# A change to a kernel

A Trainium2 kernel in raw Bass. Each change is traced through the code before it is run; then its result is given, and at the end why.

## The inputs

The reference program's inputs, by name, type and shape:

~~~text
x: float32 [4, 256, 256]
ctx_2048: float32 [4, 1601, 256]
pos_BxS2: int32 [4, 1601]
itok_BxS_4096_4607: int32 [4, 256]
mask_BxS2_bk0: bool [4, 1601]
L0_attn_qn_g: float32 [256]
L0_attn_qn_b: float32 [256]
L0_attn_kvn_g: float32 [256]
L0_attn_kvn_b: float32 [256]
L0_attn_Wq: float32 [256, 256]
L0_attn_bq: float32 [256]
L0_attn_Wkv: float32 [256, 512]
L0_attn_bkv: float32 [512]
L0_attn_Wo: float32 [256, 256]
L0_attn_bo: float32 [256]
L0_attn_ln_g: float32 [16]
L0_attn_ln_b: float32 [16]
L0_ffn_w_fc: float32 [1024, 256]
L0_ffn_w_proj: float32 [256, 1024]
L1_attn_norm_scale: float32 [256]
L1_attn_conv_w: float32 [256, 1, 4]
L1_attn_conv_b: float32 [256]
L1_attn_in_proj_w: float32 [768, 256]
L1_attn_dt_bias: float32 [256]
L1_attn_head_mix: float32 [16, 16]
L1_attn_out_proj_w: float32 [256, 256]
L1_xattn_Wq: float32 [2048, 256]
L1_xattn_Wk: float32 [512, 256]
L1_xattn_Wv: float32 [512, 256]
L1_xattn_Wo: float32 [256, 2048]
L1_xattn_q_norm_w: float32 [128]
L1_xattn_k_norm_w: float32 [128]
L1_ffn_w_gate: float32 [256, 8]
L1_ffn_wi_0: float32 [8, 256, 128]
L1_ffn_wi_1: float32 [8, 256, 128]
L1_ffn_wo: float32 [8, 128, 256]
~~~

## The kernel

This version passes the check below. Parts that the changes do not touch are left out, as marked.

~~~python
import math
from contextlib import ExitStack
import numpy as np
import concourse.bass as bass
from concourse import mybir
ALU = mybir.AluOpType
ACT = mybir.ActivationFunctionType
F32 = mybir.dt.float32
BF16 = mybir.dt.bfloat16
F16 = mybir.dt.float16
I32 = mybir.dt.int32
U32 = mybir.dt.uint32
U8 = mybir.dt.uint8
AX_X = mybir.AxisListType.X
P = 128
BATCH, SEQ, DM = 4, 256, 256
QT = SEQ // P
TILES = BATCH * QT
TOK = BATCH * SEQ
DC = DM // P
CTX = 1601
HEADS = 16
HD0 = DM // HEADS
FF = 4 * DM
FC = FF // P
MASKED = -1.0e30
class Stage:
    def __init__(self, nc, name):
        self.nc, self.name, self.ctx, self.numbers = nc, name, ExitStack(), []
# ... lines 30 to 36 left out
    def sb(self, name, shape, dt=F32):
        return self.ctx.enter_context(self.nc.sbuf_tensor(f"{self.name}_{name}", shape, dt))
    def banks(self):
        return self.ctx.enter_context(self.nc.psum_tensor(f"{self.name}_banks", [P, 8, 512], F32))
    def sem(self, name):
        s = self.ctx.enter_context(self.nc.semaphore(f"{self.name}_{name}"))
        self.numbers.append(s.num)
        return s
# ... lines 45 to 55 left out
    def link(ins):
        done[0] += 1
        ins.then_inc(sem, 1)
        engine.wait_ge(sem, done[0])
# ... lines 60 to 62 left out
        last = nc.vector.bn_stats(stats[:, t, :], x[:, t, :])
    link(last)
    for t in range(TILES):
        last = nc.vector.bn_aggr(mean_var[:, t, :], stats[:, t, :])
# ... lines 67 to 71 left out
def self_attention(nc, x, const, w):
    with Stage(nc, "self") as st:
        sb, sem = st.sb, st.sem
        ps = st.banks()
# ... lines 76 to 106 left out
        mx = sb("mx", [P, 4, 4])
        inv = sb("inv", [P, TILES, HEADS])
        p_t = sb("p_t", [P, 2, 8, P])
        att = sb("att", [P, TILES, DM])
        att_t = qin_t
        loaded, bias_added = sem("weights_loaded"), sem("bias_added")
        dve_step, rs_ready, rs_done = sem("dve_step"), sem("rs_ready"), sem("rs_done")
        xn_ready, xt_ready, qin_ready, kvin_ready = sem("xn_ready"), sem("xt_ready"), sem("qin_ready"), sem("kvin_ready")
# ... lines 115 to 117 left out
        scores_ready, scores_taken, mx_ready, sm_lowered, probs_ready = (sem(n) for n in ("scores_ready", "scores_taken", "mx_ready", "sm_lowered", "probs_ready"))
        probs_t, pt_ready, att_ready = sem("probs_t"), sem("pt_ready"), sem("att_ready")
        att_tr, attt_ready, out_ready, out_taken = sem("att_tr"), sem("attt_ready"), sem("out_ready"), sem("out_taken")
        pv_done, zeroed = sem("pv_done"), sem("zeroed")
# ... lines 122 to 125 left out
        with nc.Block() as block:
            @block.sync
            def _(sp):
# ... lines 129 to 144 left out
                ):
                    sp.dma_start(dst, src).then_inc(loaded, 16)
            @block.gpsimd
            def _(gp):
                nc.gpsimd.memset(v[:, :, :, HD0:HD0 + 1], 1.0)
                nc.gpsimd.memset(k_own[:], 0.0).then_inc(zeroed, 1)
                gp.wait_ge(xn_ready, TILES)
                gp.wait_ge(loaded, 16 * 17)
                nc.gpsimd.tensor_tensor(x[:], x[:], bcast(b_o[:], 1, TILES), ALU.add).then_inc(bias_added, 1)
                for t in range(TILES):
                    gp.wait_ge(centred, t + 1)
                    nc.gpsimd.tensor_tensor(gained[:, t % 2], gained[:, t % 2], bcast(hinv[:, t % 2, :], 2, HD0), ALU.mult).then_inc(divided, 1)
                    gp.wait_ge(divided, t + 1)
                    if t >= 2:
                        gp.wait_ge(padded_t, t - 1)
                    nc.gpsimd.tensor_tensor(padded[:, t % 2, :, 0:HD0], gained[:, t % 2], bcast(ln_b[:], 1, 2 * HEADS),
                                            ALU.add).then_inc(padded_ready, 1)
                for j in range(JOBS):
                    nk, m = keys(j), j % 4
                    gp.wait_ge(mx_ready, j + 1)
                    nc.gpsimd.tensor_tensor(sm[:, m, :, 0:nk], sm[:, m, :, 0:nk], bcast(mx[:, m, :], 2, nk),
                                            ALU.subtract).then_inc(sm_lowered, 1)
            @block.vector
            def _(ve):
# ... lines 169 to 183 left out
                for t in range(TILES):
                    nc.vector.tensor_scalar(xn[:, t, :], x[:, t, :], mean_var[:, t, 0:1], rs[:, 2, t:t + 1],
                                            ALU.subtract, ALU.mult).then_inc(xn_ready, 1)
                ve.wait_ge(loaded, 16 * 17)
                for b in range(BATCH):
                    ve.wait_ge(xt_ready, b + 1)
# ... lines 190 to 226 left out
                def normalise(t):
                    ve.wait_ge(pv_done, GROUPS * (t + 1))
# ... lines 229 to 232 left out
                for j in range(JOBS):
                    nk, k, m = keys(j), j % 2, j % 4
                    ve.wait_ge(scores_ready, j + 1)
                    if j >= 4:
                        ve.wait_ge(probs_t, j - 3)
                    ins = nc.vector.tensor_tensor(sm[:, m, :, 0:nk],
                                                  ps[:, 4 + 2 * k:6 + 2 * k, :].rearrange("p a (h n) -> p (a h) n", h=2)[:, :, 0:nk],
                                                  bcast(causal[:, SEQ - nk:SEQ], 1, 4), ALU.add)
                    ins.then_inc(scores_taken, 1)
                    ve.wait_ge(scores_taken, j + 1)
                    nc.vector.tensor_reduce(mx[:, m, :], sm[:, m, :, 0:nk], AX_X, ALU.max).then_inc(mx_ready, 1)
# ... lines 244 to 252 left out
            def _(ac):
# ... lines 254 to 256 left out
                ac.wait_ge(loaded, 16 * 17)
                for b in range(BATCH):
                    ac.wait_ge(kvin_ready, b + 1)
                    for c in range(DC):
                        last = nc.scalar.activation(qin_t[:, c, b * SEQ:(b + 1) * SEQ], ps[:, b, c * SEQ:(c + 1) * SEQ],
                                                    ACT.Identity, bias=gains[:, 1, c:c + 1], scale=gains[:, 0, c:c + 1])
                    last.then_inc(qin_ready, 1)
                ac.wait_ge(zeroed, 1)
# ... lines 265 to 268 left out
                for t in range(TILES):
# ... lines 270 to 273 left out
                    nc.scalar.copy(q_t[:, :, t * P:(t + 1) * P], bank[:, 0])
                    for i in range(4):
                        rows = slice(32 * i, 32 * i + 32)
                        last = nc.scalar.copy(k_own[rows, :, i, t * P:(t + 1) * P], bank[rows, 1])
                    last.then_inc(qkt_ready, 1)
                def copy_pt(j):
                    ac.wait_ge(probs_t, j + 1)
                    if j >= 2:
                        ac.wait_ge(pv_done, j - 1)
                    n = 4 * keys(j) // P
                    nc.scalar.copy(p_t[:, j % 2, 0:n, :],
                                   ps[:, 0:2, :].rearrange("p a (g n) -> p (a g) n", g=4)[:, 0:n, :]).then_inc(pt_ready, 1)
                for j in range(JOBS):
                    m, nk = j % 4, keys(j)
                    ac.wait_ge(sm_lowered, j + 1)
                    nc.scalar.activation(sm[:, m, :, 0:nk], sm[:, m, :, 0:nk], ACT.Exp, scale=float(HD0) ** -0.5).then_inc(probs_ready, 1)
# ... lines 290 to 292 left out
                for b in range(BATCH):
                    ac.wait_ge(att_tr, b + 1)
                    nc.scalar.copy(att_t[:, :, b * SEQ:(b + 1) * SEQ],
                                   ps[:, b, :].rearrange("p (c n) -> p c n", c=DC)).then_inc(attt_ready, 1)
            @block.tensor
            def _(pe):
                for b in range(BATCH):
                    pe.wait_ge(xn_ready, 2 * b + 2)
                    for c in range(DC):
                        for q in range(QT):
                            last = nc.tensor.transpose(ps[:, b, c * SEQ + q * P:c * SEQ + (q + 1) * P],
                                                       xn[:, b * QT + q, c * P:(c + 1) * P], const["ident"][:])
                    last.then_inc(xt_ready, 1)
                def project(t):
# ... lines 307 to 310 left out
                    tok = slice(t * P, (t + 1) * P)
                    for dst, src, wt in ((ps[:, 4 + t % 2, 0:DM], qin_t, w_qk[:, :, 0:DM]),
                                         (ps[:, 4 + t % 2, DM:2 * DM], kvin_t, w_qk[:, :, DM:2 * DM]),
                                         (ps[:, 6 + t % 2, 0:DM], kvin_t, w_v)):
                        for c in range(DC):
                            last = nc.tensor.matmul(dst, src[:, c, tok], wt[:, c, :], start=(c == 0), stop=(c == DC - 1))
# ... lines 317 to 335 left out
                def score(j):
# ... lines 337 to 339 left out
                    for half_group in range(2):
                        keep = slice(2 * half_group, 2 * half_group + 2)
                        last = nc.tensor.matmul(
                            ps[:, 4 + 2 * (j % 2) + half_group, :].rearrange("p (h n) -> p h n", h=2)[:, :, 0:nk],
                            q_t[:, g, t * P:(t + 1) * P],
                            k_own[:, g, keep, t // QT * SEQ:t // QT * SEQ + nk], start=True, stop=True)
                    last.then_inc(scores_ready, 1)
                def turn_probs(j):
                    n = keys(j) // P
                    pe.wait_ge(probs_ready, j + 1)
                    if j >= 1:
                        pe.wait_ge(pt_ready, j)
# ... lines 352 to 357 left out
                def weigh(j):
                    t, g, n = j // GROUPS, j % GROUPS, keys(j) // P
                    pe.wait_ge(pt_ready, j + 1)
                    if g == 0 and t >= 2:
                        pe.wait_ge(att_ready, t - 1)
                    for i in range(4):
                        h = 4 * g + i
                        for c in range(n):
                            last = nc.tensor.matmul(ps[:, 2 + t % 2, h * (HD0 + 1):(h + 1) * (HD0 + 1)], p_t[:, j % 2, i * n + c, :],
                                                    v[:, t // QT * QT + c, h, :],
                                                    start=(c == 0), stop=(c == n - 1))
                    last.then_inc(pv_done, 1)
                pe.wait_ge(qkv_taken, TILES)
                score(0)
                score(1)
                for j in range(JOBS):
                    if j + 2 < JOBS:
                        score(j + 2)
                    turn_probs(j)
                    if j >= 1:
                        weigh(j - 1)
                weigh(JOBS - 1)
                for b in range(BATCH):
                    pe.wait_ge(att_ready, TILES)
                    for c in range(DC):
                        for q in range(QT):
                            last = nc.tensor.transpose(ps[:, b, c * SEQ + q * P:c * SEQ + (q + 1) * P],
                                                       att[:, b * QT + q, c * P:(c + 1) * P], const["ident"][:])
                    last.then_inc(att_tr, 1)
                for t in range(TILES):
                    pe.wait_ge(attt_ready, t // QT + 1)
                    if t >= 4:
                        pe.wait_ge(out_taken, t - 3)
                    for c in range(DC):
                        last = nc.tensor.matmul(ps[:, 4 + t % 4, 0:DM], att_t[:, c, t * P:(t + 1) * P], w_o[:, c, :],
                                                start=(c == 0), stop=(c == DC - 1))
                    last.then_inc(out_ready, 1)
CTX_FULL = CTX // P
CTX_REST = CTX - CTX_FULL * P
CTX_TILES = CTX_FULL + 1
def memory_attention(nc, x, const, a):
# ... lines 399 to 449 stand in the diff
                row_stats(nc, link, x, stats, mean_var)
                nc.vector.tensor_scalar(rs[:, 0, :], mean_var[:, :, 1], 1e-5, None, ALU.add).then_inc(rs_ready, 1)
                ve.wait_ge(rs_done, 2)
# ... lines 453 to 497 stand in the diff
                    pe.wait_ge(xn_ready, 2 * b + 2)
                    for c in range(DC):
                        for q in range(QT):
# ... lines 501 to 540 stand in the diff
                    pe.wait_ge(probs_ready, t + 1)
                    turn(t, 0)
                    turn(t, 1)
                    if t + 1 < TILES:
                        score(t + 1)
                    read(t, 0)
                    turn(t, 2)
                    read(t, 1)
                    turn(t, 3)
                    read(t, 2)
                    read(t, 3)
def ternary_ffn(nc, x, const, a):
    with Stage(nc, "ffn") as st:
        sb, sem = st.sb, st.sem
        ps = st.banks()
        CLIP = 128.0 - 1e-6
        raw = [sb("raw_fc", [P, DC, FF]), sb("raw_proj", [P, FC, DM])]
        tern = [sb("tern_fc", [P, DC, FF], F16), sb("tern_proj", [P, FC, DM], F16)]
        below = sb("below", [P, DC * FF], F16)
        ones = sb("ones", [P, P])
        size = sb("size", [P, 2])
        mean_size = sb("mean_size", [P, 2])
        per_size = sb("per_size", [P, 2])
        stats = sb("stats", [P, TILES, 6])
        mean_var = sb("mean_var", [P, TILES, 2])
        rs = sb("rs", [P, 6, TILES])
        half = sb("half", [P, TILES])
        rows = sb("rows", [P, TILES, DM])
        top = sb("top", [P, 3, TILES])
        rows_hi = sb("rows_hi", [P, DC, TOK], F16)
        rows_lo = sb("rows_lo", [P, DC, TOK], F16)
        h = sb("h", [P, 2, FF])
# ... lines 573 to 578 left out
        loaded = sem("weights_loaded")
# ... lines 580 to 584 left out
        down_ready, added = sem("down_ready"), sem("added")
        with nc.Block() as block:
            @block.sync
            def _(sp):
                sp.dma_start(raw[0][:], a["L0_ffn_w_fc"].rearrange("(c p) n -> p c n", p=P)).then_inc(loaded, 16)
                sp.dma_start(raw[1][:], a["L0_ffn_w_proj"].rearrange("(c p) n -> p c n", p=P)).then_inc(loaded, 16)
            @block.gpsimd
            def _(gp):
                nc.gpsimd.memset(half[:], -0.5)
                nc.gpsimd.memset(ones[:], 1.0).then_inc(ones_ready, 1)
                gp.wait_ge(ones_ready, 1)
                for i in range(2):
                    gp.wait_ge(rs_ready, i + 1)
                    nc.gpsimd.tensor_tensor(rs[:, 2 * i + 1, :], rs[:, 2 * i, :], half[:], ALU.pow).then_inc(rs_done, 1)
                for t in range(TILES):
                    gp.wait_ge(hvar_ready, t + 1)
                    nc.gpsimd.tensor_tensor(hvar[:, 1, t:t + 1], hvar[:, 0, t:t + 1], half[:, 0:1], ALU.pow).then_inc(hvar_done, 1)
            @block.vector
            def _(ve):
# ... lines 604 to 610 left out
                ve.wait_ge(loaded, 32)
                nc.vector.tensor_reduce(size[:, 0:1], raw[0][:].rearrange("p c n -> p (c n)"), AX_X, ALU.add, apply_absolute_value=True)
                nc.vector.tensor_reduce(size[:, 1:2], raw[1][:].rearrange("p c n -> p (c n)"), AX_X, ALU.add,
# ... lines 614 to 616 left out
                def clip(dst, src, marks, t):
                    link(nc.vector.tensor_reduce(marks[:, 0, t:t + 1], src, AX_X, ALU.max, apply_absolute_value=True))
# ... lines 619 to 623 left out
                def rest(b):
                    ve.wait_ge(hi_ready, b + 1)
                    tok = slice(b * SEQ, (b + 1) * SEQ)
                    nc.vector.tensor_tensor(rows_lo[:, :, tok], ps[:, b % 2, :].rearrange("p (c n) -> p c n", c=DC),
                                            rows_hi[:, :, tok], ALU.subtract).then_inc(lo_ready, 1)
                for t in range(TILES):
                    link(nc.vector.tensor_scalar(rows[:, t, :], x[:, t, :], mean_var[:, t, 0:1], rs[:, 4, t:t + 1],
                                                 ALU.subtract, ALU.mult))
                    clip(rows[:, t, :], rows[:, t, :], top, t).then_inc(rows_ready, 1)
                    if t % 2 == 1 and t > 2:
                        rest(t // 2 - 1)
                rest(BATCH - 1)
# ... lines 636 to 639 left out
                for i in range(2):
                    flat = [r[:].rearrange("p c n -> p (c n)") for r in (raw[i], tern[i])]
                    nc.vector.tensor_scalar(below[:], flat[0], per_size[:, i:i + 1], -0.5, ALU.mult, ALU.is_lt)
                    link(nc.vector.tensor_scalar(flat[1], flat[0], per_size[:, i:i + 1], 0.5, ALU.mult, ALU.is_gt))
                    ins = nc.vector.tensor_tensor(flat[1], flat[1], below[:], ALU.subtract)
                    ins.then_inc(tern_ready, 1)
                    ve.wait_ge(tern_ready, i + 1)
                def quantise(t):
# ... lines 648 to 655 left out
                    link(nc.vector.tensor_scalar(hb, hb, hmv[:, t, 0:1], hvar[:, 1, t:t + 1], ALU.subtract, ALU.mult))
                    clip(hb, hb, htop, t).then_inc(h_clipped, 1)
                def h_rest(t):
                    ve.wait_ge(hhi_ready, t + 1)
                    nc.vector.tensor_tensor(h_lo[:, t % 2], ps[:, 4:6, :].rearrange("p a (c n) -> p (a c) n", n=P),
                                            h_hi[:, t % 2], ALU.subtract).then_inc(hlo_ready, 1)
                def add(t):
                    ve.wait_ge(down_ready, t + 1)
                    nc.vector.scalar_tensor_tensor(x[:, t, :], ps[:, 6 + t % 2, 0:DM], mean_size[:, 1:2], x[:, t, :],
                                                   ALU.mult, ALU.add).then_inc(added, 1)
# ... lines 666 to 675 left out
            def _(ac):
                for b in range(BATCH):
                    ac.wait_ge(rows_t, b + 1)
                    nc.scalar.copy(rows_hi[:, :, b * SEQ:(b + 1) * SEQ],
                                   ps[:, b % 2, :].rearrange("p (c n) -> p c n", c=DC)).then_inc(hi_ready, 1)
                def gelu(t):
# ... lines 682 to 684 left out
                    nc.scalar.activation(h[:, t % 2, :], ps[:, 2:4, :].rearrange("p a n -> p (a n)"), ACT.Gelu,
                                         scale=mean_size[:, 0:1]).then_inc(h_ready, 1)
                def high(t):
                    ac.wait_ge(h_t, t + 1)
                    if t >= 2:
                        ac.wait_ge(down_ready, t - 1)
                    nc.scalar.copy(h_hi[:, t % 2], ps[:, 4:6, :].rearrange("p a (c n) -> p (a c) n", n=P)).then_inc(hhi_ready, 1)
                gelu(0)
                for t in range(TILES):
                    if t + 1 < TILES:
                        gelu(t + 1)
                    high(t)
            @block.tensor
            def _(pe):
# ... lines 699 to 701 left out
                for b in range(BATCH):
# ... lines 703 to 705 left out
                    for c in range(DC):
                        for q in range(QT):
                            last = nc.tensor.transpose(ps[:, b % 2, c * SEQ + q * P:c * SEQ + (q + 1) * P],
# ... lines 709 to 712 left out
                def up(t):
                    if t >= 1:
                        pe.wait_ge(h_ready, t)
                    tok = slice(t * P, (t + 1) * P)
# ... lines 717 to 729 left out
                def down(t):
                    pe.wait_ge(hhi_ready, t + 1)
                    pe.wait_ge(hlo_ready, t + 1)
                    if t >= 2:
                        pe.wait_ge(added, t - 1)
# ... lines 735 to 747 left out
def gated_scan(nc, x, const, a, w):
    with Stage(nc, "scan") as st:
        sb, sem = st.sb, st.sem
        ps = st.banks()
# ... lines 752 to 758 left out
        same = sb("same", [P, HEADS])
# ... lines 760 to 786 left out
        loaded = sem("weights_loaded")
        dve_step, rs_ready, rs_done, masks_ready = sem("dve_step"), sem("rs_ready"), sem("rs_done"), sem("masks_ready")
        xr_ready, xt_ready, xt_taken, conv_done, xs_ready = sem("xr_ready"), sem("xt_ready"), sem("xt_taken"), sem("conv_done"), sem("xs_ready")
# ... lines 790 to 799 left out
        with nc.Block() as block:
            @block.sync
            def _(sp):
# ... lines 803 to 808 left out
                ):
                    sp.dma_start(dst, src).then_inc(loaded, 16)
            @block.gpsimd
            def _(gp):
# ... lines 813 to 816 left out
                gp.wait_ge(masks_ready, 1)
                nc.gpsimd.memset(chunks(keep_chunk[:])[:, :, 0:1], 0.0)
                nc.gpsimd.memset(keep_row[:].rearrange("p (b k) -> p b k", b=BATCH)[:, :, 0:1], 0.0).then_inc(masks_ready, 1)
                for i in range(2):
                    gp.wait_ge(rs_ready, i + 1)
                    nc.gpsimd.tensor_tensor(rs[:, 2 * i + 1, :], rs[:, 2 * i, :], half[:], ALU.pow).then_inc(rs_done, 1)
                gp.wait_ge(xr_ready, TILES)
                nc.gpsimd.tensor_tensor(x[:], x[:], xn[:], ALU.add).then_inc(normed_added, 1)
                gp.wait_ge(loaded, 160)
# ... lines 826 to 836 left out
            def _(ve):
# ... lines 838 to 851 left out
                ve.wait_ge(loaded, 160)
                ve.wait_ge(masks_ready, 2)
                for b in range(BATCH):
                    ve.wait_ge(xt_ready, b + 1)
# ... lines 856 to 869 left out
                rows = [P, BATCH, SEQ]
                for c in range(DC):
# ... lines 872 to 887 left out
                    nc.vector.tensor_tensor(chunks(since[:, c, :]), chunks(decay[:, c, :]),
                                            chunks(decay[:, c, :])[:, :, 0:1].to_broadcast([P, RUNS, CHUNK]),
                                            ALU.subtract).then_inc(since_ready, 1)
# ... lines 891 to 923 left out
            def _(ac):
                for c in range(DC):
                    ac.wait_ge(conv_done, c + 1)
                    nc.scalar.activation(xs[:, c, :], acc[:, c].rearrange("p b n -> p (b n)"), ACT.Silu,
                                         bias=conv_b[:, c:c + 1]).then_inc(xs_ready, 1)
                step = chain(ac, act_step)
                for c in range(DC):
                    ac.wait_ge(dt_in, c + 1)
                    step(nc.scalar.activation(dt[:, c, :], dt[:, c, :], ACT.Exp))
                    nc.scalar.activation(dt[:, c, :], dt[:, c, :], ACT.Ln, bias=1.0).then_inc(dt_ln, 1)
# ... lines 934 to 936 left out
                    nc.scalar.activation(grow[:], since[:, c, :], ACT.Exp).then_inc(grow_ready, 1)
# ... lines 938 to 940 left out
                    nc.scalar.activation(since[:, c, :], decay[:, c, :], ACT.Exp, scale=-1.0).then_inc(decay_exp, 1)
                    ac.wait_ge(runs_ready, c + 1)
                    nc.scalar.activation(runs[:, 4, :], runs[:, 3, :], ACT.Exp)
                    nc.scalar.activation(runs[:, 5, :], runs[:, 3, :], ACT.Exp, scale=-1.0).then_inc(runs_exp, 1)
# ... lines 945 to 947 left out
            def _(pe):
                for b in range(BATCH):
# ... lines 950 to 954 left out
                    last.then_inc(xt_ready, 1)
# ... lines 956 to 988 left out
QH, KVH, HD = 16, 4, 128
REP = QH // KVH
# ... lines 991 to 1004 left out
EVERY = STEPS // UNITS
AHEAD = 55
# ... lines 1007 to 1016 left out
def units_at(slot, late):
    n, rest = divmod(slot - late + AHEAD, EVERY)
# ... lines 1019 to 1056 left out
    for part in TWO_PI:
# ... lines 1058 to 1062 left out
    return engine.activation(cos, turns, ACT.Sin, scale=-1.0, bias=half_pi)
def cross_attention(nc, x, const, a, w):
    with Stage(nc, "cross") as keep:
        sb = keep.sb
        names = (("q", DC, QH * HD), ("k", DC, KVH * HD), ("v", DC, KVH * HD), ("o", QH, DM))
        w_q = [sb(f"w_q_{part}", [P, DC, QH * HD], BF16) for part in ("hi", "lo")]
        w_kv = [sb(f"w_kv_{part}", [P, DC, KVH, 2, HD], BF16) for part in ("hi", "lo")]
        w_o = [sb(f"w_o_{part}", [P, QH, DM], BF16) for part in ("hi", "lo")]
# ... lines 1071 to 1077 left out
        own_t = [sb(f"own_t_{part}", [P, DC, TOK], BF16) for part in ("hi", "lo")]
        in_t = [sb(f"in_t_{part}", [P, DC, CTX_TILES * P], BF16) for part in ("hi", "lo")]
        ctx_t = sb("ctx_t", [P, DC, CTX])
# ... lines 1081 to 1088 left out
        with Stage(nc, "cross_w") as st:
            ps = st.banks()
            row = st.sb("row", [P, TILES, DM])
# ... lines 1092 to 1097 left out
            waves_ready, gains_ready, padded, ctx_loaded, ctx_hi = (st.sem(s) for s in ("waves_ready", "gains_ready", "padded", "ctx_loaded", "ctx_hi"))
            raw = {n: st.sb(f"raw_{n}", [P, c, m]) for n, c, m in names}
            loaded, high_done = st.sem("loaded"), st.sem("high_done")
# ... lines 1101 to 1106 left out
            with nc.Block() as block:
                @block.sync
                def _(sp):
                    sp.dma_start(where[:], a["positions"][0]).then_inc(small, 16)
                    sp.dma_start(freq[:], a["c_cross_freq"].partition_broadcast(P)).then_inc(small, 16)
                    for gain, src in ((k_gain, "k_norm_w"), (q_gain, "q_norm_w")):
                        sp.dma_start(gain[:, 0, :], w[src].partition_broadcast(P)).then_inc(loaded, 16)
                        sp.dma_start(gain[:, 1, 0:H2], w[src][H2:HD].partition_broadcast(P)).then_inc(loaded, 16)
                        sp.dma_start(gain[:, 1, H2:HD], w[src][0:H2].partition_broadcast(P)).then_inc(loaded, 16)
                    sp.dma_start(own8[:], a["c_cross_own"]).then_inc(loaded, 16)
                    for n, src in (("k", "Wk"), ("v", "Wv"), ("q", "Wq")):
                        sp.dma_start(raw[n][:], w[src].rearrange("(c p) n -> p c n", p=P)).then_inc(weight_loaded[n], 16)
                    sp.dma_start(ctx_t[:], a["ctx_t"][0].rearrange("(c p) n -> p c n", p=P)).then_inc(ctx_loaded, 16)
                    sp.dma_start(raw["o"][:], w["Wo"].rearrange("(c p) n -> p c n", p=P)).then_inc(weight_loaded["o"], 16)
                @block.gpsimd
                def _(gp):
# ... lines 1123 to 1126 left out
                    gp.wait_ge(gains_ready, 1)
                    gp.wait_ge(waves_ready, 1)
# ... lines 1129 to 1132 left out
                def _(ac):
# ... lines 1134 to 1138 left out
                    for b in range(BATCH):
                        ac.wait_ge(row_t, b + 1)
                        nc.scalar.copy(own_t[0][:, :, b * SEQ:(b + 1) * SEQ], ps[:, b, :].rearrange("p (c n) -> p c n", c=DC)).then_inc(own_hi, 1)
                    def high(n, chunks):
                        ac.wait_ge(weight_loaded[n], 16)
                        for c in range(chunks):
                            last = nc.scalar.copy(part_of(n, 0, c), raw_of(n, c))
                        last.then_inc(high_done, 1)
# ... lines 1147 to 1149 left out
                    ac.wait_ge(ctx_loaded, 16)
                    nc.scalar.copy(in_t[0][:, :, 0:CTX], ctx_t[:]).then_inc(ctx_hi, 1)
                    ac.wait_ge(weight_loaded["o"], 16)
                    nc.scalar.copy(w_o[0][:], raw["o"][:]).then_inc(high_done, 1)
# ... lines 1154 to 1163 left out
                def _(ve):
# ... lines 1165 to 1170 left out
                    ve.wait_ge(loaded, 16 * 7)
# ... lines 1172 to 1176 left out
                    for t in range(TILES):
                        nc.vector.tensor_scalar(row[:, t, :], x[:, t, :], mean_var[:, t, 0:1], rs[:, 2, t:t + 1],
                                                ALU.subtract, ALU.mult).then_inc(row_ready, 1)
                    for b in range(BATCH):
                        ve.wait_ge(own_hi, b + 1)
                        tok = slice(b * SEQ, (b + 1) * SEQ)
# ... lines 1183 to 1189 left out
                    ve.wait_ge(ctx_loaded, 16)
# ... lines 1191 to 1197 left out
def cross_stream(nc, x, const, a, w_q, w_kv, w_o, k_gain, q_gain, freq, ones, own, half, own_t, in_t, ctx_t,
                 where, where_f, angle, turns, sin, k_tab, q_tab):
    with Stage(nc, "stream") as st:
        sb, sem = st.sb, st.sem
        ps = st.banks()
        cos = angle
        SCALE = float(HD) ** -0.5
        BEHIND = 2
        k_t = [sb(f"k_t_{part}", [P, 2, KT * P], BF16) for part in ("hi", "lo")]
        q_t = [sb(f"q_t_{part}", [P, 3, REP, SEQ], BF16) for part in ("hi", "lo")]
# ... lines 1208 to 1217 left out
        shift = sb("shift", [P, REP * QT], BF16)
# ... lines 1219 to 1224 left out
        att = [sb(f"att_{part}", [P, REP, SEQ], BF16) for part in ("hi", "lo")]
        projected, squared, v_taken, taken = sem("projected"), sem("squared"), sem("v_taken"), sem("taken")
        var_ready, summed, rms_ready, normed_ready = sem("var_ready"), sem("summed"), sem("rms_ready"), sem("normed_ready")
        turned, hi_ready, lo_ready = sem("turned"), sem("hi_ready"), sem("lo_ready")
        piece_ready, piece_taken, shift_ready = sem("piece_ready"), sem("piece_taken"), sem("shift_ready")
        side_ready, side_taken = sem("side_ready"), sem("side_taken")
        scored, lowered_ready, p32_ready, acc_ready, weighed = (sem(s) for s in ("scored", "lowered_ready", "p32_ready", "acc_ready", "weighed"))
        att_hi, att_lo, out_ready, added = sem("att_hi"), sem("att_lo"), sem("out_ready"), sem("added")
        ctx_loaded, ctx_hi, ctx_ready = sem("ctx_loaded"), sem("ctx_hi"), sem("ctx_ready")
# ... lines 1234 to 1261 left out
        def projected_heads(u, n):
# ... lines 1263 to 1266 left out
            some = part_tiles(u, n)
            return bank.rearrange("p (z e n) -> p z e n", z=2, e=2)[:, 0:some.stop - some.start, 0, :]
        def projected_values(u, n):
            some = part_tiles(u, n)
# ... lines 1271 to 1287 left out
        with nc.Block() as block:
# ... lines 1289 to 1298 left out
            def _(pe):
                def matmuls(out, tile, b, moving, terms):
                    order = [(one, two, c) for one, two in ((0, 0), (0, 1), (1, 0)) for c in range(DC)]
                    for n in terms:
                        one, two, c = order[n]
                        if tile < QT:
                            rows = own_t[one][:, c, (QT * b + tile) * P:(QT * b + tile + 1) * P]
                        else:
                            rows = in_t[one][:, c, (tile - QT) * P:(tile - QT + 1) * P]
# ... lines 1308 to 1423 left out
            def _(ac):
                wave_step = chain(ac, act_step)
                def exponent(step):
                    r = rows_of(step % STEPS // HALVES)
                    ac.wait_ge(lowered_ready, step + 1)
                    if step >= 4:
                        ac.wait_ge(weighed, step - 3)
                        ac.wait_ge(acc_ready, step - 3)
                    nc.scalar.activation(p32[0:r, step % 4, :], lowered[0:r, step % 3, :], ACT.Exp, scale=SCALE).then_inc(p32_ready, 1)
                def square(u, n):
# ... lines 1434 to 1438 left out
                    heads, some = projected_heads(u, n), part_tiles(u, n)
# ... lines 1440 to 1448 left out
                def high(u):
                    g, i, chunk = unit(u)
                    ac.wait_ge(turned, u + 1)
                    if i < QT:
                        if g >= 3:
                            ac.wait_ge(scored, STEPS * (g - 2))
                    elif g >= 2:
                        ac.wait_ge(scored, chunk_keys_free(g - 2, chunk))
                    nc.scalar.copy(place(0, u), turned_heads(u)).then_inc(hi_ready, 1)
# ... lines 1458 to 1544 left out
            def _(ve):
# ... lines 1546 to 1567 left out
                def rotate(u, n):
                    g, i, chunk = unit(u)
                    b, k = divmod(g, KVH)
                    heads, some = projected_heads(u, n), part_tiles(u, n)
# ... lines 1572 to 1614 left out
                def add_out(g, n):
# ... lines 1616 to 1619 left out
                    for q in range(QT):
                        tok = QT * (g // KVH) + q
# ... lines 1622 to 1663 left out
def expert_ffn(nc, x, const, a, w):
    with Stage(nc, "moe") as st:
        sb, sem = st.sb, st.sem
        ps = st.banks()
# ... lines 1668 to 1677 left out
        xn_t = sb("xn_t", [P, DC, TOK])
# ... lines 1679 to 1682 left out
        two = sb("two", [P, 3, TILES])
# ... lines 1684 to 1687 left out
        loaded = sem("weights_loaded")
        dve_step, rs_ready, rs_done = sem("dve_step"), sem("rs_ready"), sem("rs_done")
        xn_ready, xt_ready, xnt_ready = sem("xn_ready"), sem("xt_ready"), sem("xnt_ready")
        logits_ready, diff_ready, exp_ready = sem("logits_ready"), sem("diff_ready"), sem("exp_ready")
        up_ready, act_ready, inner_ready, down_ready, added = sem("up_ready"), sem("act_ready"), sem("inner_ready"), sem("down_ready"), sem("added")
# ... lines 1693 to 1806 left out
    w.update(cos=a["c_self_cos"], sin=a["c_self_sin"], causal=a["c_self_causal"])
# ... lines 1808 to 1847 left out
def constants():
# ... lines 1849 to 1851 left out
    pick = np.zeros((BATCH, BATCH, P), np.float32)
    for b in range(BATCH):
        pick[b, b] = 1.0
# ... lines 1855 to 1907 left out
~~~

## The check

Each version is built for the chip and then run in the instruction-level simulator with its race detector on. The run must end, and the outputs must be finite and agree with the reference within bounds. A version can fail by a data race, a semaphore race, a deadlock, NaN or inf, wrong values, a read of memory that it has not written, or a refusal by the build. The simulator fills memory that was never written with NaN and refuses most reads of bytes that still belong to an earlier tile.

## Change 1, to the kernel above

~~~diff
--- before.py
+++ after.py
@@ -399,51 +399,87 @@
     with Stage(nc, "memory") as st:
         sb, sem = st.sb, st.sem
         ps = st.banks()
-        ctx_t = sb("ctx_t", [P, BATCH, DC, CTX])
-        ctx = sb("ctx", [P, BATCH, CTX_TILES, DM])
-        flags = sb("flags", [BATCH, CTX], U8)
-        barred = sb("barred", [BATCH, CTX], BF16)
-        pick_raw = sb("pick_raw", [BATCH, BATCH, P])
-        pick = sb("pick", [BATCH, BATCH, P], BF16)
+        TURNS = 4
+        raw_t = sb("raw_t", [P, 2, DC, CTX])
+        raw = sb("raw", [P, 2, CTX_TILES, DM])
+        ctx_t = [sb(f"ctx_t_{part}", [P, 2, DC, CTX], BF16) for part in ("hi", "lo")]
+        ctx = [sb(f"ctx_{part}", [P, 2, CTX_TILES, DM], BF16) for part in ("hi", "lo")]
+        flags = sb("flags", [P, BATCH, CTX], U8)
+        barred = sb("barred", [P, 2, CTX])
         stats = sb("stats", [P, TILES, 6])
         mean_var = sb("mean_var", [P, TILES, 2])
         rs = sb("rs", [P, 6, TILES])
         half = sb("half", [P, TILES])
         xn = sb("xn", [P, TILES, DM])
-        xn_t = sb("xn_t", [P, DC, TOK])
+        xn_t = [sb(f"xn_t_{part}", [P, DC, TOK], BF16) for part in ("hi", "lo")]
         mx = sb("mx", [P, TILES])
         shift = sb("shift", [P, TILES])
         sums = sb("sums", [P, TILES])
         seen = sb("seen", [P, TILES])
         gain = sb("gain", [P, TILES])
+        masked = sb("masked", [P, CTX])
         probs = sb("probs", [P, 2, CTX])
-        p_t = sb("p_t", [P, 2, 4, P])
-        loaded = [sem(f"ctx_loaded{b}") for b in range(BATCH)]
-        mask_loaded, barred_ready = sem("mask_loaded"), sem("barred_ready")
+        p_t = [sb(f"p_t_{part}", [P, 2, 4, P], BF16) for part in ("hi", "lo")]
+        turned_loaded = [sem(f"turned_loaded{b}") for b in range(BATCH)]
+        plain_loaded = [sem(f"plain_loaded{b}") for b in range(BATCH)]
+        mask_loaded, barred_ready, zeroed = sem("mask_loaded"), sem("barred_ready"), sem("zeroed")
+        turned_hi, turned_lo, plain_hi, plain_lo = sem("turned_hi"), sem("turned_lo"), sem("plain_hi"), sem("plain_lo")
         dve_step, rs_ready, rs_done = sem("dve_step"), sem("rs_ready"), sem("rs_done")
-        xn_ready, xt_ready, xnt_ready = sem("xn_ready"), sem("xt_ready"), sem("xnt_ready")
-        scores_ready, shift_ready, probs_ready = sem("scores_ready"), sem("shift_ready"), sem("probs_ready")
-        turned, pt_ready, pv_done, added = sem("turned"), sem("pt_ready"), sem("pv_done"), sem("added")
+        xn_ready, xt_ready, xnt_hi, xnt_lo = sem("xn_ready"), sem("xt_ready"), sem("xnt_hi"), sem("xnt_lo")
+        scores_ready, masked_ready, shift_ready, probs_ready = sem("scores_ready"), sem("masked_ready"), sem("shift_ready"), sem("probs_ready")
+        turned, pt_hi, pt_lo, pv_done, added = sem("turned"), sem("pt_hi"), sem("pt_lo"), sem("pv_done"), sem("added")
         SCALE = float(DM) ** -0.5
         CHUNKS = [(s, min(512, CTX - s)) for s in range(0, CTX, 512)]
-        def scores(t):
+        TERMS = ((0, 0), (0, 1), (1, 0))
+        def scores():
             return ps[:, 0:4, :].rearrange("p a n -> p (a n)")[:, 0:CTX]
+        def turned_probs(t, g):
+            n = TURNS * t + g
+            if g < TURNS - 1:
+                return ps[:, 4 + n % 2, :].rearrange("p (c n) -> p c n", c=4), slice(0, P), slice(0, 4)
+            return ps[0:CTX_REST, 4 + n % 2, 0:P].unsqueeze(1), slice(0, CTX_REST), slice(0, 1)
         with nc.Block() as block:
             @block.sync
             def _(sp):
-                sp.dma_start(flags[:], a["mask_BxS2_bk0"]).then_inc(mask_loaded, 16)
-                sp.dma_start(pick_raw[:], a["c_pick"]).then_inc(mask_loaded, 16)
                 for b in range(BATCH):
-                    sp.dma_start(ctx_t[:, b], a["ctx_t"][b].rearrange("(c p) n -> p c n", p=P)).then_inc(loaded[b], 16)
-                    sp.dma_start(ctx[:, b, 0:CTX_FULL, :], a["ctx_2048"][b, 0:CTX_FULL * P, :].rearrange("(t p) d -> p t d", p=P))\
-                        .then_inc(loaded[b], 16)
-                    sp.dma_start(ctx[0:CTX_REST, b, CTX_FULL, :], a["ctx_2048"][b, CTX_FULL * P:CTX, :]).then_inc(loaded[b], 16)
+                    if b >= 2:
+                        sp.wait_ge(turned_lo, b - 1)
+                    sp.dma_start(raw_t[:, b % 2], a["ctx_t"][b].rearrange("(c p) n -> p c n", p=P)).then_inc(turned_loaded[b], 16)
+                    if b == 0:
+                        for row in range(BATCH):
+                            sp.dma_start(flags[:, row], a["mask_BxS2_bk0"][row].partition_broadcast(P)).then_inc(mask_loaded, 16)
+                        sp.wait_ge(zeroed, 1)
+                    if b >= 2:
+                        sp.wait_ge(plain_lo, b - 1)
+                    sp.dma_start(raw[:, b % 2, 0:CTX_FULL, :], a["ctx_2048"][b, 0:CTX_FULL * P, :].rearrange("(t p) d -> p t d", p=P))\
+                        .then_inc(plain_loaded[b], 16)
+                    sp.dma_start(raw[0:CTX_REST, b % 2, CTX_FULL, :], a["ctx_2048"][b, CTX_FULL * P:CTX, :]).then_inc(plain_loaded[b], 16)
             @block.gpsimd
             def _(gp):
+                nc.gpsimd.memset(raw[:, :, CTX_FULL, :], 0.0).then_inc(zeroed, 1)
                 nc.gpsimd.memset(half[:], -0.5).then_inc(rs_done, 1)
                 gp.wait_ge(rs_done, 1)
                 gp.wait_ge(rs_ready, 1)
                 nc.gpsimd.tensor_tensor(rs[:, 1, :], rs[:, 0, :], half[:], ALU.pow).then_inc(rs_done, 1)
+                gp.wait_ge(mask_loaded, 16 * BATCH)
+                def bar(b):
+                    if b >= 2:
+                        gp.wait_ge(masked_ready, QT * (b - 1))
+                    nc.gpsimd.tensor_scalar(barred[:, b % 2], flags[:, b], -MASKED, MASKED, ALU.mult, ALU.add).then_inc(barred_ready, 1)
+                def plain_rest(b):
+                    gp.wait_ge(plain_hi, b + 1)
+                    if b >= 2:
+                        gp.wait_ge(pv_done, TURNS * QT * (b - 1))
+                    nc.gpsimd.tensor_tensor(ctx[1][:, b % 2], raw[:, b % 2], ctx[0][:, b % 2], ALU.subtract).then_inc(plain_lo, 1)
+                bar(0)
+                plain_rest(0)
+                for b in range(1, BATCH):
+                    bar(b)
+                    gp.wait_ge(turned_hi, b + 1)
+                    if b >= 2:
+                        gp.wait_ge(scores_ready, QT * (b - 1))
+                    nc.gpsimd.tensor_tensor(ctx_t[1][:, b % 2], raw_t[:, b % 2], ctx_t[0][:, b % 2], ALU.subtract).then_inc(turned_lo, 1)
+                    plain_rest(b)
             @block.vector
             def _(ve):
                 link = chain(ve, dve_step)
@@ -453,45 +489,88 @@
                 for t in range(TILES):
                     nc.vector.tensor_scalar(xn[:, t, :], x[:, t, :], mean_var[:, t, 0:1], rs[:, 1, t:t + 1],
                                             ALU.subtract, ALU.mult).then_inc(xn_ready, 1)
-                ve.wait_ge(mask_loaded, 32)
-                nc.vector.tensor_copy(pick[:], pick_raw[:])
-                nc.vector.tensor_scalar(barred[:], flags[:], -MASKED, MASKED, ALU.mult, ALU.add).then_inc(barred_ready, 1)
+                for b in range(BATCH):
+                    ve.wait_ge(xnt_hi, b + 1)
+                    tok = slice(b * SEQ, (b + 1) * SEQ)
+                    nc.vector.tensor_tensor(xn_t[1][:, :, tok], ps[:, 4 + b, :].rearrange("p (c n) -> p c n", c=DC), xn_t[0][:, :, tok],
+                                            ALU.subtract).then_inc(xnt_lo, 1)
+                ve.wait_ge(turned_loaded[0], 16)
+                ve.wait_ge(turned_hi, 1)
+                nc.vector.tensor_tensor(ctx_t[1][:, 0], raw_t[:, 0], ctx_t[0][:, 0], ALU.subtract).then_inc(turned_lo, 1)
+                def mask(t):
+                    ve.wait_ge(scores_ready, t + 1)
+                    ve.wait_ge(barred_ready, t // QT + 1)
+                    if t >= 1:
+                        ve.wait_ge(probs_ready, t)
+                    nc.vector.tensor_tensor_reduce(masked[:], scores(), barred[:, t // QT % 2], 1.0, 3.0 * MASKED, ALU.add, ALU.max,
+                                                   mx[:, t:t + 1]).then_inc(masked_ready, 1)
+                    ve.wait_ge(masked_ready, t + 1)
+                    nc.vector.tensor_scalar(shift[:, t:t + 1], mx[:, t:t + 1], -SCALE, None, ALU.mult).then_inc(shift_ready, 1)
+                def rest(t, g):
+                    n = TURNS * t + g
+                    part, rows, some = turned_probs(t, g)
+                    ve.wait_ge(pt_hi, n + 1)
+                    nc.vector.tensor_tensor(p_t[1][rows, n % 2, some, :], part, p_t[0][rows, n % 2, some, :], ALU.subtract).then_inc(pt_lo, 1)
                 def add_read(t):
                     ve.wait_ge(probs_ready, t + 1)
                     nc.vector.tensor_scalar(seen[:, t:t + 1], mx[:, t:t + 1], MASKED / 2, None, ALU.is_gt)
                     link(nc.vector.reciprocal(gain[:, t:t + 1], sums[:, t:t + 1]))
                     link(nc.vector.tensor_tensor(gain[:, t:t + 1], gain[:, t:t + 1], seen[:, t:t + 1], ALU.mult))
-                    ve.wait_ge(pv_done, 4 * (t + 1))
+                    ve.wait_ge(pv_done, TURNS * (t + 1))
                     nc.vector.scalar_tensor_tensor(x[:, t, :], ps[:, 6 + t % 2, 0:DM], gain[:, t:t + 1], x[:, t, :],
                                                    ALU.mult, ALU.add).then_inc(added, 1)
-                for t in range(TILES):
-                    ve.wait_ge(scores_ready, t + 1)
-                    link(nc.vector.tensor_reduce(mx[:, t:t + 1], scores(t), AX_X, ALU.max))
-                    nc.vector.tensor_scalar(shift[:, t:t + 1], mx[:, t:t + 1], -SCALE, None, ALU.mult).then_inc(shift_ready, 1)
+                mask(0)
+                for t in range(TILES):
+                    rest(t, 0)
+                    rest(t, 1)
+                    if t + 1 < TILES:
+                        mask(t + 1)
+                    rest(t, 2)
                     if t >= 1:
                         add_read(t - 1)
+                    rest(t, 3)
                 add_read(TILES - 1)
             @block.scalar
             def _(ac):
+                def turned_high(b):
+                    ac.wait_ge(turned_loaded[b], 16)
+                    if b >= 2:
+                        ac.wait_ge(scores_ready, QT * (b - 1))
+                    nc.scalar.copy(ctx_t[0][:, b % 2], raw_t[:, b % 2]).then_inc(turned_hi, 1)
+                def plain_high(b):
+                    ac.wait_ge(plain_loaded[b], 32)
+                    if b >= 2:
+                        ac.wait_ge(pv_done, TURNS * QT * (b - 1))
+                    nc.scalar.copy(ctx[0][:, b % 2], raw[:, b % 2]).then_inc(plain_hi, 1)
+                def exponent(t):
+                    ac.wait_ge(shift_ready, t + 1)
+                    if t >= 2:
+                        ac.wait_ge(turned, TURNS * (t - 1))
+                    nc.scalar.activation(probs[:, t % 2, :], masked[:], ACT.Exp, bias=shift[:, t:t + 1], scale=SCALE,
+                                         accum_out=sums[:, t:t + 1]).then_inc(probs_ready, 1)
+                def high(t, g):
+                    n = TURNS * t + g
+                    part, rows, some = turned_probs(t, g)
+                    ac.wait_ge(turned, n + 1)
+                    if n >= 2:
+                        ac.wait_ge(pv_done, n - 1)
+                    nc.scalar.copy(p_t[0][rows, n % 2, some, :], part).then_inc(pt_hi, 1)
+                turned_high(0)
                 for b in range(BATCH):
                     ac.wait_ge(xt_ready, b + 1)
-                    nc.scalar.copy(xn_t[:, :, b * SEQ:(b + 1) * SEQ],
-                                   ps[:, 4 + b, :].rearrange("p (c n) -> p c n", c=DC)).then_inc(xnt_ready, 1)
-                for t in range(TILES):
-                    ac.wait_ge(shift_ready, t + 1)
-                    if t >= 2:
-                        ac.wait_ge(turned, 4 * (t - 1))
-                    nc.scalar.activation(probs[:, t % 2, :], scores(t), ACT.Exp, bias=shift[:, t:t + 1], scale=SCALE,
-                                         accum_out=sums[:, t:t + 1]).then_inc(probs_ready, 1)
-                    for g in range(4):
-                        n = 4 * t + g
-                        ac.wait_ge(turned, n + 1)
-                        if n >= 2:
-                            ac.wait_ge(pv_done, n - 1)
-                        if g < 3:
-                            nc.scalar.copy(p_t[:, n % 2], ps[:, 4 + n % 2, :].rearrange("p (c n) -> p c n", c=4)).then_inc(pt_ready, 1)
-                        else:
-                            nc.scalar.copy(p_t[0:CTX_REST, n % 2, 0, :], ps[0:CTX_REST, 4 + n % 2, 0:P]).then_inc(pt_ready, 1)
+                    nc.scalar.copy(xn_t[0][:, :, b * SEQ:(b + 1) * SEQ], ps[:, 4 + b, :].rearrange("p (c n) -> p c n", c=DC)).then_inc(xnt_hi, 1)
+                plain_high(0)
+                exponent(0)
+                for t in range(TILES):
+                    high(t, 0)
+                    high(t, 1)
+                    b, q = divmod(t, QT)
+                    if b + 1 < BATCH:
+                        (turned_high, plain_high)[q](b + 1)
+                    high(t, 2)
+                    if t + 1 < TILES:
+                        exponent(t + 1)
+                    high(t, 3)
             @block.tensor
             def _(pe):
                 for b in range(BATCH):
@@ -501,40 +580,42 @@
                             last = nc.tensor.transpose(ps[:, 4 + b, c * SEQ + q * P:c * SEQ + (q + 1) * P],
                                                        xn[:, b * QT + q, c * P:(c + 1) * P], const["ident"][:])
                     last.then_inc(xt_ready, 1)
-                pe.wait_ge(barred_ready, 1)
-                pe.wait_ge(xnt_ready, BATCH)
+                pe.wait_ge(xnt_lo, BATCH)
                 def score(t):
                     b = t // QT
                     if t % QT == 0:
-                        pe.wait_ge(loaded[b], 48)
+                        pe.wait_ge(turned_lo, b + 1)
                     if t >= 1:
-                        pe.wait_ge(probs_ready, t)
+                        pe.wait_ge(masked_ready, t)
                     for i, (s, n) in enumerate(CHUNKS):
-                        for c in range(DC):
-                            nc.tensor.matmul(ps[:, i, 0:n], xn_t[:, c, t * P:(t + 1) * P], ctx_t[:, b, c, s:s + n],
-                                             start=(c == 0), stop=False)
-                        last = nc.tensor.matmul(ps[:, i, 0:n], pick[:, b, :], barred[:, s:s + n], start=False, stop=True)
+                        for one, two in TERMS:
+                            for c in range(DC):
+                                last = nc.tensor.matmul(ps[:, i, 0:n], xn_t[one][:, c, t * P:(t + 1) * P], ctx_t[two][:, b % 2, c, s:s + n],
+                                                        start=(one == two and c == 0), stop=(one == 1 and c == DC - 1))
                     last.then_inc(scores_ready, 1)
                 def turn(t, g):
-                    n = 4 * t + g
+                    n = TURNS * t + g
                     if n >= 2:
-                        pe.wait_ge(pt_ready, n - 1)
-                    for i in range(4 if g < 3 else 1):
+                        pe.wait_ge(pt_lo, n - 1)
+                    for i in range(4 if g < TURNS - 1 else 1):
                         k = 4 * g + i
                         w = min(P, CTX - k * P)
                         last = nc.tensor.transpose(ps[0:w, 4 + n % 2, i * P:(i + 1) * P], probs[:, t % 2, k * P:k * P + w],
                                                    const["ident"][:])
                     last.then_inc(turned, 1)
                 def read(t, g):
-                    n = 4 * t + g
-                    pe.wait_ge(pt_ready, n + 1)
+                    n, b = TURNS * t + g, t // QT
+                    pe.wait_ge(pt_lo, n + 1)
                     if g == 0 and t >= 2:
                         pe.wait_ge(added, t - 1)
-                    for i in range(4 if g < 3 else 1):
+                    if g == 0 and t % QT == 0:
+                        pe.wait_ge(plain_lo, b + 1)
+                    for i in range(4 if g < TURNS - 1 else 1):
                         k = 4 * g + i
                         w = min(P, CTX - k * P)
-                        last = nc.tensor.matmul(ps[:, 6 + t % 2, 0:DM], p_t[0:w, n % 2, i, :], ctx[0:w, t // QT, k, :],
-                                                start=(k == 0), stop=(k == CTX_TILES - 1))
+                        for one, two in TERMS:
+                            last = nc.tensor.matmul(ps[:, 6 + t % 2, 0:DM], p_t[one][0:w, n % 2, i, :], ctx[two][0:w, b % 2, k, :],
+                                                    start=(k == 0 and one == two), stop=(k == CTX_TILES - 1 and one == 1))
                     last.then_inc(pv_done, 1)
                 score(0)
                 for t in range(TILES):
~~~

### Trace

1. Hunks in order.
   - Declarations: `ctx_t` and `ctx` become bf16 hi/lo pairs with 2 slots. New are `raw_t`, `raw`, fp32 `barred`, broadcast `flags` and `masked`. `xn_t` and `p_t` become pairs.
   - Semaphores: `turned_loaded[b]`, `plain_loaded[b]`, `zeroed`, `turned_hi/lo`, `plain_hi/lo`, `masked_ready`, `xnt_hi/lo` and `pt_hi/lo` are added.
   - SP: ring loads into two slots. GpSimd: memset, `bar`, `plain_rest`, and the low parts of `ctx_t` for b=1..3.
   - Vector: low parts, `mask`, `rest`. Scalar: high parts, `exponent`.
   - PE: three-term products. The `pick` matmul is gone, with its `barred_ready` and `loaded[b]` waits.

2. Space per partition. CTX_FULL=12, CTX_REST=65, CTX_TILES=13. `raw_t` 25616, `raw` 26624, `ctx_t` 2·12808, `ctx` 2·13312, `flags` 6404, `barred` 12808, `xn` 8192, `xn_t` 8192, `masked` 6404, `probs` 12808, `p_t` 4096, small ones about 640. The sum is near 164,000 bytes. `x` adds 8192. About 208 KiB is usable, so tens of KiB remain. There are 31 semaphores in the stage.

3. Is every byte of `raw` written before `nc.scalar.copy(ctx[0][:, b % 2], raw[:, b % 2])`? Tiles 0..11 come from the first DMA and rows 0..64 of tile 12 from the second. Rows 65..127 of tile 12 come from `memset(raw[:, :, CTX_FULL, :], 0.0)`, which covers both slots. SP holds at `sp.wait_ge(zeroed, 1)` before either plain load, and Scalar waits `plain_loaded[b]` for 32, the full count of both DMAs. Later batches rewrite only rows 0..64, so the zeros stay.

4. Ring reuse on SP. At b=2, `turned_lo` ≥ 1 precedes overwriting `raw_t[0]`. That increment follows `turned_hi` ≥ 1, so both readers have finished. `plain_lo` ≥ 1 likewise covers `raw[0]`, since `plain_rest(0)` waits `plain_hi` 1. At b=3 both values are 2. Each batch has its own `turned_loaded[b]` and `plain_loaded[b]`, and `mask_loaded` is awaited at 64, all four DMAs.

5. `turned_lo` has two incrementers, Vector for b=0 and GpSimd for b=1..3. Could GpSimd's increment satisfy PE's wait for 1? GpSimd first waits `turned_hi` ≥ 2. Scalar issues `turned_high(1)` only after `high(0, 1)`, which waits `turned` ≥ 2, which follows PE's `score(0)`, which itself waited `turned_lo` ≥ 1. Vector's increment is therefore always first, and SP's wait for 1 can be met first only by it too.

6. Converted slots. `turned_high(2)` waits `scores_ready` ≥ 2, so scores 0 and 1 have read `ctx_t[0][0]`. Vector's read of that slot ended before `turned_lo` 1, which preceded the load it waits for. `plain_high(2)` waits `pv_done` ≥ 8, the eight groups of tiles 0 and 1. GpSimd repeats the counts for the low parts: 2 and 8 at b=2, 4 and 16 at b=3. `bar(2)` waits `masked_ready` ≥ 2 and `bar(3)` waits 4, the last masks using those slots.

7. PSUM banks 0..3: `score(t)` waits `masked_ready` ≥ t, so `mask(t-1)`, now their only reader, is done. The exponent reads `masked` in SBUF, and `mask(t)` waits `probs_ready` ≥ t before overwriting it. The old wait on `probs_ready` in `score` is thus no longer needed for the banks.

8. Banks 4 and 5: can Scalar and Vector read one bank together? `rest(n)` waits `pt_hi` ≥ n+1, so `high(n)` has ended. `high(n+1)` uses the other bank, and `turn(n+2)` waits `pt_lo` ≥ n+1. `high(n+2)` needs that turn, so it comes after `rest(n)`. In the prologue Scalar copies bank 4+b and Vector follows after `xnt_hi` b+1. PE turns into banks 4 and 5 only past `xnt_lo` ≥ 4.

9. `p_t` slots: `high(n)` waits `pv_done` ≥ n-1, so `read(n-2)` ended. That read waited `pt_lo` ≥ n-1, so `rest(n-2)` had ended too. `rest(n)` inherits this through `pt_hi`. For g=3, w=65. Rows 0..64 and index 0 are written and `read` takes `p_t[one][0:w, ...]`, so no unwritten rows are read. `unsqueeze(1)` gives [65,1,128] against [65,1,128].

10. Progress, first tile. Scalar does `turned_high(0)`; Vector makes `turned_lo` 1; GpSimd's `bar(0)` needs 64 on the mask. PE does `score(0)`; Vector does `mask(0)`; Scalar does `exponent(0)` after `plain_high(0)`. PE does turns 0 and 1, then `score(1)` with `masked_ready` 1. `read(0,0)` needs `pt_lo` 1 and `plain_lo` 1, which GpSimd gives before `bar(1)`. Vector's `mask(1)` precedes `rest(0,2)`. Scalar's `exponent(1)` follows `high(0,2)` and its shift is already due.

11. Middle: PE at t=3 reaches `score(4)`, needing `turned_lo` 3. GpSimd needs `plain_hi` 2 (Scalar at t=1), `bar(2)`, then `turned_hi` 3 (Scalar at t=2). Nothing there depends on `score(4)`. Scalar's `plain_high(2)` at t=3 follows `high(3,1)` and needs `pv_done` 8, already given by tile 1. PE at t=5 needs `turned_lo` 4: GpSimd's `plain_rest(2)` uses `plain_hi` 3 from t=3, and `turned_hi` 4 comes at Scalar t=4. The last slot, `plain_rest(3)`, needs `plain_hi` 4 from t=5, and `read(6,0)` waits `plain_lo` 4. No cycle appears.

12. End of ring: `add_read(t-1)` sits before `rest(t,3)` on Vector and needs `pv_done` 4t, all issued before tile t's turns. `read(t+1,0)` needs `added` ≥ t, which that call supplies. At t=7 the last `add_read(7)` needs 32, which PE reaches.

13. Arithmetic. The start flag is true only for term (0,0) at c=0, or at k=0 in `read`; stop only on term (1,0) at the last c or k. Each chunk has its own bank, and `read` has one open group in bank 6+t%2. The dropped lo·lo product is about 2^-16 relative or smaller. `barred` is 0 or -1e30 in fp32. A fully barred row gives a maximum near -1e30, so `seen` is 0; exp(0)=1 keeps the sum finite.

14. Operands: `tensor_tensor_reduce` has one PSUM input and one SBUF input, within the Trainium skill's PSUM page limit of one PSUM tensor for VectorE. Its argument order is not shown by any printed line and the Trainium skill does not say. Read as scale 1.0 and start -3e30, it gives the masked maximum, and `ve.wait_ge(masked_ready, t + 1)` protects `mx`. GpSimd operands are all SBUF. bf16 pairs match on both sides of each matmul.

15. Forecast: no fault is found in the printed lines. The riskiest new access is the two-engine `turned_lo` with ring overwrites of `raw_t`, closed by `gp.wait_ge(turned_hi, b + 1)` and `sp.wait_ge(turned_lo, b - 1)`. What remains is the builder's acceptance of the fused reduce, so a pass is expected.

Verdict before the run: it passes the check (chance of passing: 85 in 100).

### Result

The version passed the check. It also gave the right result on a Trainium2 chip.

## Why change 1 passed

A near version failed with a data race:

~~~text
RaceCondition: Serialization hazard (Pool instruction with Q7 core 0 writing SBUF partitions 64-79 then Pool instruction with Q7 core 4 writing SBUF partitions 64-79): the earlier instruction is Pool instruction #57 and engine Pool is only synchronized with Pool instructions through #56 when the current instruction issues; two Q7 cores both reading, or both writing, the same 16 SBUF partitions at the same time can corrupt data and hang the Pool engine (seen on trn2 hardware). Make the Pool engine wait for the earlier instruction's completion before it issues the current one.
Earlier instruction:
[cut]
~~~

From that version to this one:

~~~diff
--- before.py
+++ after.py
@@ -457,5 +457,5 @@
             @block.gpsimd
             def _(gp):
-                nc.gpsimd.memset(raw[CTX_REST // 32 * 32:P, :, CTX_FULL, :], 0.0).then_inc(zeroed, 1)
+                nc.gpsimd.memset(raw[:, :, CTX_FULL, :], 0.0).then_inc(zeroed, 1)
                 nc.gpsimd.memset(half[:], -0.5).then_inc(rs_done, 1)
                 gp.wait_ge(rs_done, 1)
~~~

The easiest place to break was the start of the memory stage's GpSimd queue. Two memsets stand there with no wait between them: `memset(raw[:, :, CTX_FULL, :], 0.0)` and `memset(half[:], -0.5)`. The first wait, `gp.wait_ge(rs_done, 1)`, comes only after both.

The near version started the first memset at `CTX_REST // 32 * 32`, which is 65 // 32 * 32 = 64. Q7 cores are counted from the operand's start partition, so core 0 wrote partitions 64-79. `half[:]` starts at partition 0, so its core 4 writes 64-79. The message names exactly this meeting of cores 0 and 4. Its instruction #57 is likely the `raw` memset, since the printed text does not name the tensors.

The rule comes from the message: two cores may not both write the same 16 partitions at once. The GPSIMD page adds that consecutive Pool instructions are no barrier between cores.

With `raw[:, ...]` both memsets start at 0, so one core serves each group of 16 partitions in both. The other Pool operands in this stage also start at 0. `sp.wait_ge(zeroed, 1)` still orders the memset before both plain loads, which then overwrite rows 0 to 64 of tile 12 and leave zeros in 65 to 127.

The trace in hindsight. The forecast was right. Steps 3 to 12 carried it, on reuse of slots, banks and semaphore values. The trace's counts hold on recount: about 164,000 bytes, 31 semaphores, waits of 2 and 4 for masks, 8 and 16 for `pv_done`.

The near version's hazard was not tested. Step 3 used the full-partition memset only for data coverage and its order before the loads, and no step compared start partitions on the Pool queue.

The result settles the doubt of step 14: the build accepts `tensor_tensor_reduce` as written, and its values are right. That step had rested on a guess about argument order.

To carry over. When a Pool instruction on a slice with a nonzero start partition is added, map its Q7 cores from that start and compare them with neighbouring Pool instructions that no completion wait separates.
